# A change to a kernel

A Trainium2 kernel in raw Bass. Each change is traced through the code before it is run; then its result is given, and at the end why.

## The inputs

From the reference program:

~~~python
kernel_name = 'mk_early_fusion_embed_d1_tok_img768_r4_80bb74'
~~~

The reference program's inputs, by name, type and shape:

~~~text
x: float32 [32, 3, 96, 96]
x_txt: int32 [32, 32]
L0_tok_W: float32 [192, 3840]
L0_tok_b: float32 [192]
L0_tok_gamma: float32 [192]
L0_tok_beta: float32 [192]
L0_txt_weight: float32 [50257, 192]
L0_attn_qkv_w: float32 [576, 192]
L0_attn_qkv_b: float32 [576]
L0_attn_proj_w: float32 [192, 192]
L0_attn_proj_b: float32 [192]
L0_ffn_f_know: float32 [128, 192, 128]
L0_ffn_r_know: float32 [128, 128, 192]
L0_ffn_W_fk: float32 [192, 64]
L0_ffn_b_fk: float32 [64]
L0_ffn_W_rk: float32 [192, 64]
L0_ffn_b_rk: float32 [64]
L0_ffn_emb_fk: float32 [128, 64]
L0_ffn_emb_rk: float32 [128, 64]
~~~

## The kernel

This version passes the check below. Parts that the changes do not touch are left out, as marked.

~~~python
from contextlib import ExitStack
import numpy as np
import concourse.bass as bass
from concourse import mybir
F32 = mybir.dt.float32
BF16 = mybir.dt.bfloat16
I32 = mybir.dt.int32
U32 = mybir.dt.uint32
U16 = mybir.dt.uint16
ALU = mybir.AluOpType
ACT = mybir.ActivationFunctionType
AX = mybir.AxisListType
BATCH, CHANNELS, IMAGE, PATCH = 32, 3, 96, 16
D = 192
HALF = D // 2
# ... lines 16 to 19 left out
S = NPATCH + NTEXT
T = BATCH * S
# ... lines 22 to 30 left out
MARK = 3.0e38
# ... lines 32 to 59 stand in the diff
    with ctx:
        def sb(name, shape, dt=F32):
            return ctx.enter_context(nc.sbuf_tensor(name, shape, dt))
        sem = {}
        def S_(name):
            sem[name] = ctx.enter_context(nc.semaphore(name))
        def dram(name, shape, dt=F32):
# ... lines 67 to 74 stand in the diff
        ones_f = sb("ones_f", [P, P])
        upper_b = sb("upper_b", [P, P], BF16)
        ones_b = sb("ones_b", [P, P], BF16)
        upper_f = sb("upper_f", [P, P])
        upper_in = sb("upper_in", [P, P])
# ... lines 80 to 84 left out
        iota_e = sb("iota_e", [P, NE])
        iota_t = sb("iota_t", [P, max(SPILLS)])
        head_mask = sb("head_mask", [HALF, HH])
        early = sb("early", [P, 38 * D])
        wa = early[:, 0:16 * D].rearrange("p (s d) -> p s d", d=D)
        wl = early[:, 16 * D:24 * D].rearrange("p (s d) -> p s d", d=D)
# ... lines 91 to 110 stand in the diff
        tokT = sb("tokT", [HALF, 2, 4 * NPATCH])
# ... lines 112 to 134 left out
        srec = sb("srec", [S, HEADS])
# ... lines 136 to 142 stand in the diff
        t_q = sb("t_q", [P, P])
        t_e = sb("t_e", [P, 2, 2, NE])
# ... lines 145 to 151 stand in the diff
        idx = sb("idx", [P, NT, 2, 8], U32)
# ... lines 153 to 174 stand in the diff
        s_f = sb("s_f", [P, K4])
        s_i = sb("s_i", [P, 4, K4], I32)
        t_h = sb("t_h", [P, DEPTH, D])
# ... lines 178 to 189 stand in the diff
        turn_bank = [bank[0], bank[1], bank[6], bank[7]]
        ps_pred = bank[0:2]
        ps_true = bank[2:4]
        ps_front, ps_vp, ps_pt, ps_eo = bank[4], bank[5], bank[6], bank[7]
        for name in (
# ... lines 195 to 202 left out
            *[f"t_in{d}" for d in range(DEPTH)], "t_stat", "t_aggr", "t_eps", "t_rstd", "t_shift", "t_norm", "t_turn", "t_xt", "t_qmm",
# ... lines 204 to 214 stand in the diff
        block = ctx.enter_context(nc.Block())
        def own16(b, par):
            return b * 8 + (16 - 8 * par)
        def slots_of(eng, slot):
# ... lines 219 to 229 left out
        def is_static(b):
            return isinstance(b, int)
        def runs(b, lo, hi):
            return not is_static(b) or lo <= b <= hi
        def route_in_turn(step):
            for i in range(-3, NT):
                step(i)
        def part_of(i):
# ... lines 238 to 255 stand in the diff
            return j * (each // DEPTH) + (each - each // DEPTH * d)
        class Steps:
            def __init__(self, eng, name, per_tile):
                self.eng, self.sem, self.per, self.at, self.base = eng, sem[name], per_tile, per_tile, 0
            def start(self, i):
                assert self.at == self.per, self.at
                self.base, self.at = i * self.per, 0
            def done(self, ins):
                ins.then_inc(self.sem, 1)
                self.at += 1
            def wait(self):
                self.eng.wait_ge(self.sem, self.base + self.at)
# ... lines 268 to 271 left out
        def _(sp):
# ... lines 273 to 318 left out
            sp.wait_ge(sem["zeroed"], 2)
# ... lines 320 to 326 stand in the diff
                if runs(b, 0, BATCH - 1):
                    load_residual(b, par)
# ... lines 329 to 337 stand in the diff
                    load_images(quad(b, m, 2))
# ... lines 339 to 354 left out
            for i in range(DEPTH):
# ... lines 356 to 385 stand in the diff
                    sp.wait_ge(sem["summed2"], i - 1)
                sp.dma_start(t_h[:, i % 2, :], h1[i * P:(i + 1) * P, :]).then_inc(sem[f"res_in{i % 2}"], 16)
            def store_out(i):
                sp.wait_ge(sem["summed2"], i + 1)
                sp.dma_start(out_rows[i * P:(i + 1) * P, :], g_sum[:, i % DEPTH, :]).then_inc(sem[f"out_done{i % DEPTH}"], 16)
                if i + 2 < NT:
                    load_res(i + 2)
            def load_sums(g, n):
# ... lines 394 to 397 left out
                rows = slots_g[g][n * GROUP * P:(n + 1) * GROUP * P, :]
# ... lines 399 to 404 stand in the diff
                    sp.wait_ge(sem[f"spread{d}"], 16 * K4 * in_turn(d, end))
# ... lines 406 to 419 left out
        def _(pool):
# ... lines 421 to 525 left out
            def t_rstd(i):
# ... lines 527 to 530 left out
                nc.gpsimd.tensor_tensor(mv2[:, 1:2], mv2[:, 1:2], eps_col[:], ALU.add).then_inc(sem["t_eps"], 1)
# ... lines 532 to 534 left out
                nc.gpsimd.tensor_scalar(mv2[:, 3:4], mv2[:, 0:1], mv2[:, 2:3], -1.0, ALU.mult, ALU.mult).then_inc(sem["t_shift"], 1)
            def t_one_hot(i):
                if i >= 2:
                    pool.wait_ge(sem["t_pos"], i - 1)
# ... lines 539 to 547 stand in the diff
                nc.gpsimd.tensor_scalar(t_hot[:, i % 3], t_e[:, i % 2], MARK / 2, None, ALU.is_ge).then_inc(sem["t_hot"], 1)
# ... lines 549 to 554 left out
# ... lines 555 to 566 stand in the diff
                for k in range(K4):
                    nc.gpsimd.indirect_dma_start(g_in[:, i % DEPTH, k, 0:width], None, src,
                                                 bass.IndirectOffsetOnAxis(s_all[:, r - 1, i, k:k + 1], 0)).then_inc(sem[f"got{i % DEPTH}"], 16)
            def spread_sums(i):
                pool.wait_ge(sem["summed1"], i + 1)
# ... lines 572 to 597 stand in the diff
                for i in range(first, end):
                    fetch(2, i, slots_y[part_of(i)], D)
        @block.scalar
        def _(act):
            def copy_xt(b, par):
# ... lines 603 to 605 left out
                nc.scalar.activation(xnT[:, par], ps_front[0:HALF, 0:2 * S].rearrange("p (c s) -> p c s", c=2),
                                     ACT.Copy).then_inc(sem["xt_copied"], 1)
# ... lines 608 to 699 left out
            def t_query(i):
# ... lines 701 to 703 left out
                nc.scalar.activation(t_q[:], bank[1][:, 0:P], ACT.Identity, bias=rt_b[:, 0:1]).then_inc(sem["t_qd"], 1)
            def t_exped(i):
# ... lines 706 to 711 left out
# ... lines 712 to 718 stand in the diff
                if i + 3 < NT:
                    t_norm(i + 3)
                if i >= 0:
                    t_placed(i)
# ... lines 723 to 726 left out
# ... lines 727 to 748 stand in the diff
                d = j % DEPTH
                if j >= DEPTH:
                    act.wait_ge(sem[f"m_out{d}"], 16 * (in_turn(d, GROUPS) + j // DEPTH))
                for t in range(GROUP):
                    act.wait_ge(sem["m_mm1"], j * GROUP + t + 1)
                    nc.scalar.activation(m_y[:, d, t, :], bank[2 + t][:, 0:D], ACT.Copy).then_inc(sem["m_done1"], 1)
                act.wait_ge(sem["m_done1"], (j + 1) * GROUP)
                act.dma_start(slots_y[g][(j - FIRST_GROUP[g]) * GROUP * P:(j - FIRST_GROUP[g] + 1) * GROUP * P, :].rearrange("(p t) d -> p t d", p=P),
                              m_y[:, d]).then_inc(sem[f"m_out{d}"], 16)
# ... lines 758 to 761 left out
        def _(pe):
# ... lines 763 to 920 left out
            def t_logits(i):
# ... lines 922 to 925 left out
                nc.tensor.matmul(logits_of(i).rearrange("p r n -> p (r n)"), t_q[:], emb_t[:], start=True, stop=True).then_inc(sem["t_logit"], 1)
            def t_position(i):
                at = bank[3 + i % 2][:, 0:2 * NE]
                if i < NT:
                    pe.wait_ge(sem["t_hot"], i + 1)
# ... lines 931 to 937 stand in the diff
                if i < NT:
                    last = nc.tensor.matmul(at, upper_b[:], t_hot[:, i % 3].rearrange("p r n -> p (r n)"), start=(i == 0), stop=True)
# ... lines 940 to 951 left out
# ... lines 952 to 998 stand in the diff
                    pe.wait_ge(sem[f"h_in{d}"], 16 * (j // DEPTH + 1))
                if j >= 1:
                    pe.wait_ge(sem["m_xt1"], (j - 1) * GROUP + t + 1)
                nc.tensor.transpose(turn_bank[t][:, 0:P], m_h[:, d, t, :], ident[:]).then_inc(sem["m_turn1"], 1)
            def multiply_second(j, t, matrices, spill):
                pe.wait_ge(sem["m_xt1"], j * GROUP + t + 1)
                if j >= 1:
# ... lines 1006 to 1014 stand in the diff
                for t in range(0, GROUP, AHEAD):
                    for ahead in range(t + AHEAD, t + 2 * AHEAD):
                        if ahead < GROUP:
                            turn_second(j, ahead)
                        elif j + 1 < stop:
# ... lines 1020 to 1026 stand in the diff
                for jj in range(PART_GROUPS[g]):
# ... lines 1028 to 1038 stand in the diff
            def plain():
                dve.sem_inc(sem["dve_steps"], 1)
# ... lines 1041 to 1072 left out
            def take8(b, par, r):
                base = 16 * b + 4 * r
# ... lines 1075 to 1198 left out
                    dve.wait_ge(sem["t_hot"], i - 1)
# ... lines 1200 to 1202 left out
            def t_step(i):
# ... lines 1204 to 1209 left out
                if 0 <= i + 1 < NT:
# ... lines 1211 to 1243 stand in the diff
            steps.wait()
            nc.vector.sem_inc(sem["tiles_known"], 1)
# ... lines 1246 to 1256 stand in the diff
                                                          ALU.is_equal, ALU.mult, accum_out=s_f[:, k:k + 1])
                st.done(last)
                st.wait()
                st.done(nc.vector.scalar_tensor_tensor(s_i[:, 0], idf[:, i, r], float(size), s_f[:], ALU.mult, ALU.add))
                st.wait()
# ... lines 1262 to 1264 left out
                st.wait()
# ... lines 1266 to 1272 left out
            nc.vector.tensor_reduce(e_sum[:], e_all[:], AX.X, ALU.add).then_inc(sem["t_weights"], 1)
            dve.wait_ge(sem["t_exped"], NT)
            dve.wait_ge(sem["t_weights"], 3)
            nc.vector.scalar_tensor_tensor(z_all[:], z_all[:], 1e-8, e_sum[:], ALU.mult, ALU.add).then_inc(sem["t_weights"], 1)
            dve.wait_ge(sem["t_weights"], 4)
            nc.vector.reciprocal(e_sum[:], z_all[:]).then_inc(sem["t_weights"], 1)
# ... lines 1279 to 1303 stand in the diff
                d = i % DEPTH
                st.start(i)
                dve.wait_ge(sem[f"got{d}"], 16 * K4 * (i // DEPTH + 1 + (in_turn(d) if r == 2 else 0)))
                if i >= DEPTH:
                    dve.wait_ge(sem[f"spread{d}"], 16 * K4 * (i // DEPTH)) if r == 1 else dve.wait_ge(sem[f"out_done{d}"], 16 * (i // DEPTH))
                elif r == 2:
                    dve.wait_ge(sem[f"spread{d}"], 16 * K4 * in_turn(d))
                for k in range(K4):
# ... lines 1312 to 1316 left out
                    ins = nc.vector.scalar_tensor_tensor(g_sum[:, d, 0:width], g_in[:, d, k, 0:width], w,
# ... lines 1318 to 1322 left out
                if r == 2:
                    st.wait()
                    dve.wait_ge(sem[f"res_in{i % 2}"], 16 * (i // 2 + 1))
                    nc.vector.tensor_tensor(g_sum[:, d, :], g_sum[:, d, :], t_h[:, i % 2, :], ALU.add).then_inc(sem["summed2"], 1)
# ... lines 1327 to 1346 stand in the diff
        "w_qkv", "qk_bias", "row_vec", "w_proj", "f_know", "r_know", "w_route", "route_bias", "emb"]
def lay_out(x, x_txt, L0_tok_W, L0_tok_b, L0_tok_gamma, L0_tok_beta, L0_txt_weight, L0_attn_qkv_w,
# ... lines 1349 to 1365 left out
    rows = lambda *v: np.broadcast_to(np.stack(v)[None], (P, len(v), D))
# ... lines 1367 to 1393 left out
~~~

## The check

Each version is built for the chip and then run in the instruction-level simulator with its race detector on. The run must end, and the outputs must be finite and agree with the reference within bounds. A version can fail by a data race, a semaphore race, a deadlock, NaN or inf, wrong values, a read of memory that it has not written, or a refusal by the build. The simulator fills memory that was never written with NaN and refuses most reads of bytes that still belong to an earlier tile. The race detector takes semaphore waits and drains, with what follows from them, as order. Queue order serves between TensorE's matmuls and transposes, except in the row-tile case below; on another engine it does not order a compute instruction's write after an earlier compute instruction's read, whatever the distance. It also counts as data races, when nothing orders them, two engines on one PSUM bank and 32-partition quadrant, reads included; two matmuls from different row tiles of one tiling mode into one bank and quadrant; and two Pool instructions in which different Q7 cores both read or both write the same 16 partitions, the cores being counted from each operand's start partition. A wait on an engine's compute instruction covers its earlier compute instructions. Most reads of SBUF or PSUM bytes last written under another tensor's name are refused, padding included.

## Change 1, to the kernel above

~~~diff
--- before.py
+++ after.py
@@ -32,28 +32,26 @@
 NE, R, DS, K4 = 128, 128, 64, 4
 P = 128
 NT = T // P
-SPILL = T * K4 // P
-TILES = SPILL + NE
-SLOTS = TILES * P
 HALVED = P // 2
-PARTS = ((0, 7), (7, NT))
-SPILLS = (SPILL,) + tuple((end - first) * P * K4 // HALVED for first, end in PARTS)
-SPILL_AT = (0, SPILLS[0], SPILLS[0] + SPILLS[1])
-PART_ROWS = ((NE + SPILLS[1]) * HALVED, (NE + SPILLS[2]) * HALVED)
+PARTS = ((0, 9), (9, NT))
+SPILLS = tuple((end - first) * P * K4 // HALVED for first, end in PARTS for r in range(2))
+SPILL_AT = tuple(sum(SPILLS[:q]) for q in range(4))
+PART_ROWS = tuple((NE + SPILLS[2 * g]) * HALVED for g in range(2))
 PT = HEADS * (HD + 1)
 FIRST, LAST = 4, 24
 N_ZERO = 28
-ZERO_W = TILES * D // N_ZERO
+ZERO_X = tuple(-(-n // (P * 7)) * 7 * D // N_ZERO for n in PART_ROWS)
 ZERO_G = tuple(-(-n // (P * 7)) * 7 * R // N_ZERO for n in PART_ROWS)
 GROUP = 4
-GROUPS = TILES // GROUP
-MAIN = NE // GROUP
-PART_GROUPS = (PART_ROWS[0] // (GROUP * P), PART_ROWS[1] // (GROUP * P))
+PART_GROUPS = tuple(n // (GROUP * P) for n in PART_ROWS)
 PART_MAIN = NE * HALVED // (GROUP * P)
 FIRST_GROUP = (0, PART_GROUPS[0])
+GROUPS = sum(PART_GROUPS)
 DEPTH = 4
 AHEAD = 2
-R_CHUNK = 8
+CHUNK = 8
+CHUNKS = NE // CHUNK
+LATE = 13
 def build(nc, a_x, l_x, text_ids, w_shift_a, w_shift_l, w_mid_a, w_mid_l, tok_vec, tok_bias, vocab,
           w_qkv, qk_bias, row_vec, w_proj, f_know, r_know, w_route, route_bias, emb, out):
     ctx = ExitStack()
@@ -67,8 +65,8 @@
             return nc.dram_tensor(name, shape, dt, kind="Internal").ap()
         h0 = dram("h0", [T, D])
         h1 = dram("h1", [T, D])
-        slots_x = dram("slots_x", [SLOTS, D])
-        slots_h = dram("slots_h", [SLOTS, R])
+        slots_x = [dram(f"slots_x{g}", [ZERO_X[g] * N_ZERO * P // D, D]) for g in range(2)]
+        slots_h = [dram(f"slots_h{g}", [PART_ROWS[g], R]) for g in range(2)]
         slots_g = [dram(f"slots_g{g}", [ZERO_G[g] * N_ZERO * P // R, R]) for g in range(2)]
         slots_y = [dram(f"slots_y{g}", [PART_ROWS[g], D]) for g in range(2)]
         ident = sb("ident", [P, P])
@@ -91,20 +89,24 @@
         wma = early[:, 24 * D:28 * D].rearrange("p (s d) -> p s d", d=D)
         wml = early[:, 28 * D:30 * D].rearrange("p (s d) -> p s d", d=D)
         text = early[:, 30 * D:38 * D].rearrange("p (s d) -> p s d", d=D)
-        m_w = early[:, 0:DEPTH * GROUP * 2 * P].rearrange("p (g t f) -> p g t f", g=DEPTH, t=GROUP)
-        m_x = early[:, DEPTH * GROUP * 2 * P:DEPTH * GROUP * (2 * P + D)].rearrange("p (g t f) -> p g t f", g=DEPTH, t=GROUP)
+        m_x = early[:, 0:DEPTH * GROUP * D].rearrange("p (g t f) -> p g t f", g=DEPTH, t=GROUP)
+        m_h = early[:, 0:DEPTH * GROUP * R].rearrange("p (g t f) -> p g t f", g=DEPTH, t=GROUP)
+        xn_from = DEPTH * GROUP * D
+        xn_all = early[:, xn_from:xn_from + NT * D].rearrange("p (i d) -> p i d", d=D)
+        g_in = early[:, xn_from:xn_from + DEPTH * K4 * D].rearrange("p (g k d) -> p g k d", g=DEPTH, k=K4)
+        g_sum = early[:, xn_from + NT * D:xn_from + (NT + DEPTH) * D].rearrange("p (g d) -> p g d", d=D)
+        w_rt = sb("w_rt", [HALF, 2, P])
+        rt_b = sb("rt_b", [P, 1])
+        emb_t = sb("emb_t", [P, 2 * NE])
+        shared_from = (nc.sbuf_base + 31) // 32 * 32
         tok_row = sb("tok_row", [P, 2, D])
         tok_b = sb("tok_b", [HALF, 2])
         qkv = sb("qkv", [HALF, 2, 3 * D])
         qk_b = sb("qk_b", [HALF, 4])
         row_b = sb("row_b", [P, 2, D])
         wp = sb("wp", [HALF, 2, D])
-        w_rt = sb("w_rt", [HALF, 2, P])
-        rt_b = sb("rt_b", [P, 1])
         emb_n = sb("emb_n", [P, 2, DS])
-        emb_t = sb("emb_t", [P, 2 * NE])
-        shared_from = nc.sbuf_base
-        zero = sb("zero", [P, ZERO_W])
+        zero = sb("zero", [P, max(ZERO_X)])
         ids = sb("ids", [P, 8], I32)
         xa = sb("xa", [P, 4, HALO, HALO])
         xl = sb("xl", [P, 4, HALO, HALO // 2])
@@ -136,7 +138,11 @@
         pT = sb("pT", [S, 2, HH * S])
         oT = sb("oT", [HALF, 2, S])
         h1b = sb("h1b", [S, 2, D])
-        xn_all = sb("xn_all", [P, NT, D])
+        emb_s = sb("emb_s", [P, 2, DS])
+        emb_m = sb("emb_m", [P, 8])
+        late_from = shared_from + LATE * CHUNK * 2 * R * 4
+        assert nc.sbuf_base <= late_from
+        sb("pad", [P, (late_from - nc.sbuf_base) // 4])
         t_stat = sb("t_stat", [P, 2, 8])
         t_mv = sb("t_mv", [P, 2, 4])
         t_xT = sb("t_xT", [HALF, 2, P])
@@ -145,7 +151,7 @@
         t_junk = sb("t_junk", [P, 2, 2, NE])
         t_hot = sb("t_hot", [P, 3, 2, NE], BF16)
         t_seen = sb("t_seen", [P, 2, 2, NE], BF16)
-        seen_before = sb("seen_before", [P, NE], BF16)
+        seen_before = sb("seen_before", [P, 2, NE], BF16)
         top = sb("top", [P, NT, 2, 8])
         t_four = sb("t_four", [P, 2, 2, 8])
         t_nm = sb("t_nm", [P, NT, 2])
@@ -153,22 +159,20 @@
         e_all = sb("e_all", [P, NT, 2, K4])
         e_sum = sb("e_sum", [P, NT, 2])
         z_all = sb("z_all", [P, NT, 2])
-        count = sb("count", [P, 3, NE])
-        emb_s = sb("emb_s", [P, 2, DS])
-        emb_m = sb("emb_m", [P, 8])
-        ntile_i = sb("ntile_i", [P, 6], I32)
-        ntile = sb("ntile", [P, 3])
-        ntile_b = sb("ntile_b", [P, 3, NE])
-        ends = sb("ends", [P, 3])
+        count = sb("count", [P, 4, NE])
+        ntile_i = sb("ntile_i", [P, 2, 4], I32)
+        ntile = sb("ntile", [P, 4])
+        ntile_b = sb("ntile_b", [P, 4, NE])
+        ends = sb("ends", [P, 4])
         ended = sb("ended", [P, sum(SPILLS)])
-        shared_from = (shared_from + 31) // 32 * 32
-        pad = NE * D * 4 - (nc.sbuf_base - shared_from)
-        if pad > 0:
-            sb("pad", [P, pad // 4 + 8])
+        shared_size = NE * 2 * R * 4
+        assert nc.sbuf_base <= shared_from + shared_size, (nc.sbuf_base, shared_from + shared_size)
+        sb("rest", [P, (shared_from + shared_size - nc.sbuf_base) // 4 + 8])
+        f_all = nc.alloc_sbuf_tensor_at("f_all", [P, NE, 2 * R], F32, offset=shared_from)
         r_all = nc.alloc_sbuf_tensor_at("r_all", [P, NE, D], F32, offset=shared_from)
-        place = sb("place", [P, NT, 2, NE])
+        place = sb("place", [P, 2, NT, NE])
         idf = sb("idf", [P, NT, 2, K4])
-        base = sb("base", [P, 3, NE])
+        base = sb("base", [P, 4, NE])
         s_at = sb("s_at", [P, NE])
         s_over = sb("s_over", [P, NE])
         s_hit = sb("s_hit", [P, K4, NE])
@@ -178,12 +182,8 @@
         weights = sb("weights", [P, NT, 2, K4])
         tile_e = sb("tile_e", [P, sum(SPILLS)], I32)
         s_all = sb("s_all", [P, 2, NT, K4], I32)
-        g_in = m_x
-        g_sum = sb("g_sum", [P, DEPTH, D])
-        m_xT = sb("m_xT", [P, GROUP, 2 * P])
-        m_quarters = m_xT[:].rearrange("p t (q s) -> p t q s", q=4)
-        m_halves = m_quarters[:, :, 0:4:3, :]
-        m_h = sb("m_h", [P, DEPTH, GROUP, R])
+        m_xT = place[:, 0].rearrange("p i n -> p (i n)")[:, 0:GROUP * 8 * HALVED].rearrange("p (t c s) -> p t c s", t=GROUP, c=2)
+        m_halves = m_xT.rearrange("p t c (q s) -> p t c q s", q=4)[:, :, :, 0:4:3, :]
         m_y = sb("m_y", [P, DEPTH, GROUP, D])
         m_yh = m_y[:].rearrange("p g t f -> p (g t f)")[:, 0:DEPTH * GROUP * R].rearrange("p (g t f) -> p g t f", g=DEPTH, t=GROUP)
         bank = [ctx.enter_context(nc.psum_tensor(f"bank{i}", [P, 512], F32)) for i in range(8)]
@@ -204,11 +204,11 @@
             "t_qd", "t_logit", "t_peak", "t_index", "t_marked", "t_exped", "t_hot", "t_seen", "t_pos", "t_placed",
             "t_weights", "fresh", "base_steps",
             "base_products", "tiles_known",
-            "halves_cleared", "slot_steps0", "slot_steps1", "slots_known0", "slots_known1", "sent0", "sent1",
+            "weights_known", "halves_cleared", "f_in0", "f_in1", "slot_steps0", "slot_steps1", "slots_known0", "slots_known1", "sent0", "sent1",
             *[f"got{d}" for d in range(DEPTH)], "sum_steps1", "sum_steps2", "summed1", "summed2",
             *[f"spread{d}" for d in range(DEPTH)], "r_in",
             "res_in0", "res_in1", *[f"out_done{d}" for d in range(DEPTH)], "pool_steps",
-            *[f"{n}{d}" for d in range(DEPTH) for n in ("m_in", "h_in", "m_out", "m_over", "m_w")],
+            *[f"{n}{d}" for d in range(DEPTH) for n in ("m_in", "h_in", "m_out")],
             *[f"{n}{r}" for r in range(2) for n in ("m_turn", "m_xt", "m_mm", "m_done")],
         ):
             S_(name)
@@ -238,18 +238,15 @@
             return 0 if i < PARTS[0][1] else 1
         def own(i, par, each):
             return i * (each // 2) + (each - each // 2 * par)
-        def groups_of(eng, body):
-            for j in range(DEPTH):
-                body(j, j % DEPTH, False)
-            with eng.Fori(DEPTH, MAIN - 2 * DEPTH + 1, DEPTH) as j:
-                for d in range(DEPTH):
-                    body(j + d, d, False)
-            for j in range(MAIN - DEPTH, MAIN + DEPTH):
-                body(j, j % DEPTH, j >= MAIN)
-            with eng.Fori(MAIN + DEPTH, GROUPS - DEPTH, DEPTH) as j:
-                for d in range(DEPTH):
-                    body(j + d, d, True)
-            body(GROUPS - 1, (GROUPS - 1) % DEPTH, True)
+        def first_order(g):
+            main = list(range(PART_MAIN))
+            spill = list(range(PART_MAIN, PART_GROUPS[g]))
+            return main + spill if g == 0 else spill + main
+        def matrix_numbers(eng, q, jj):
+            at = SPILL_AT[q] + (jj - PART_MAIN) * 2 * GROUP
+            return nc.values_load_multi_w_load_instructions(
+                tile_e[0:1, at:at + 2 * GROUP], engines=[eng], min_val=0, max_val=NE - 1,
+                skip_runtime_bounds_check_because="tile_e is a count of matrices, cut off at NE - 1")[1]
         def in_turn(d, n=NT):
             return len(range(d, n, DEPTH))
         def own_d(j, d, each):
@@ -320,7 +317,7 @@
             def store_h1(b, par):
                 sp.wait_ge(sem["h1_done"], b + 1)
                 sp.dma_start(h1[bass.ds(b * S, S), :], h1b[:, par, :]).then_inc(sem[f"h1_out{par}"], 16)
-            slots_flat = slots_x.rearrange("(p s) d -> p (s d)", p=P)
+            slots_x_flat = [rows.rearrange("(p s) d -> p (s d)", p=P) for rows in slots_x]
             slots_g_flat = [rows.rearrange("(p s) d -> p (s d)", p=P) for rows in slots_g]
             def slot(b, m):
                 par = m % 2
@@ -329,9 +326,8 @@
                 if par == 0 and runs(b, 0, BATCH - 4):
                     load_h0(b + 3, 1)
                 if runs(b, 2, BATCH - 3):
-                    sp.dma_start(slots_flat[:, bass.ds((b - 2) * ZERO_W, ZERO_W)], zero[:]).then_inc(sem["slots_zeroed"], 16)
-                    for g, width in enumerate(ZERO_G):
-                        sp.dma_start(slots_g_flat[g][:, bass.ds((b - 2) * width, width)], zero[:, 0:width]).then_inc(sem["slots_zeroed"], 16)
+                    for rows, width in zip(slots_x_flat + slots_g_flat, ZERO_X + ZERO_G):
+                        sp.dma_start(rows[:, bass.ds((b - 2) * width, width)], zero[:, 0:width]).then_inc(sem["slots_zeroed"], 16)
                 if runs(b, 3, BATCH + 1):
                     store_h1(b - 3, 1 - par)
                 if m == 0 and runs(b, 0, BATCH - 12):
@@ -356,30 +352,41 @@
                 load_h1(i)
             for par in range(2):
                 sp.wait_ge(sem[f"h1_out{par}"], 16 * (BATCH // 2))
+            def load_f(c):
+                sp.dma_start(f_all[0:HALF, c * CHUNK:(c + 1) * CHUNK, :],
+                             f_know[:, c * CHUNK:(c + 1) * CHUNK, :]).then_inc(sem["f_in0" if c < LATE else "f_in1"], 16)
+            sp.wait_ge(sem["slots_zeroed"], 4 * 16 * N_ZERO)
             for i in range(DEPTH, NT):
                 load_h1(i)
-            def load_spill(matrices, rows, j, d):
-                numbers = nc.values_load_multi_w_load_instructions(
-                    tile_e[0:1, bass.ds((j - MAIN) * GROUP, GROUP)], engines=[mybir.EngineType.SP], min_val=0, max_val=NE - 1,
-                    skip_runtime_bounds_check_because="tile_e is a count of matrices, cut off at NE - 1")[1]
-                for t, e in enumerate(numbers):
-                    sp.dma_start(m_w[0:rows, d, t:t + 1, 0:matrices.shape[2]],
-                                 matrices[:, bass.ds(e, 1), :]).then_inc(sem[f"m_over{d}"], 16)
-            def load_first(j, d, spill):
-                if not is_static(j) or j >= DEPTH:
-                    sp.wait_ge(sem["m_mm0"], (j - DEPTH + 1) * GROUP)
-                if spill:
-                    load_spill(f_know, HALF, j, d)
-                else:
-                    sp.dma_start(m_w[0:HALF, d, :, :], f_know[:, bass.ds(j * GROUP, GROUP), :]).then_inc(sem[f"m_w{d}"], 16)
+                load_f(i - DEPTH)
+            sp.wait_ge(sem["weights_known"], 1)
             sp.wait_ge(sem["tiles_known"], 1)
-            groups_of(sp, load_first)
-            sp.wait_ge(sem["slots_known0"], NT)
-            sp.wait_ge(sem["sent0"], 16 * K4 * 9)
-            sp.wait_ge(sem["sent1"], 16 * K4 * 8)
-            sp.wait_ge(sem["m_mm0"], TILES)
-            for e in range(0, NE, R_CHUNK):
-                sp.dma_start(r_all[:, e:e + R_CHUNK, :], r_know[:, e:e + R_CHUNK, :]).then_inc(sem["r_in"], 16)
+            for c in range(LATE, CHUNKS):
+                load_f(c)
+            def load_rows(g, n):
+                j = FIRST_GROUP[g] + n
+                d = j % DEPTH
+                if j >= DEPTH:
+                    sp.wait_ge(sem["m_turn0"], (j - DEPTH + 1) * GROUP)
+                at = first_order(g)[n] * GROUP * P
+                sp.dma_start(m_x[:, d], slots_x[g][at:at + GROUP * P, :].rearrange("(p t) d -> p t d", p=P)).then_inc(sem[f"m_in{d}"], 16)
+            def load_r(c):
+                last_use = -(-(c + 1) * CHUNK * D // (CHUNK * 2 * R)) - 1
+                sp.wait_ge(sem["m_mm0"], (FIRST_GROUP[1] + PART_GROUPS[1] - PART_MAIN + last_use + 1) * GROUP)
+                sp.dma_start(r_all[:, c * CHUNK:(c + 1) * CHUNK, :], r_know[:, c * CHUNK:(c + 1) * CHUNK, :]).then_inc(sem["r_in"], 16)
+            for g, (first, end) in enumerate(PARTS):
+                sp.wait_ge(sem[f"sent{g}"], 16 * K4 * (end - first))
+                for n in range(DEPTH):
+                    load_rows(g, n)
+                chunk = 0
+                for n in range(PART_GROUPS[g]):
+                    if n + DEPTH < PART_GROUPS[g]:
+                        load_rows(g, n + DEPTH)
+                    while g == 1 and chunk < CHUNKS and n > PART_GROUPS[1] - PART_MAIN + -(-(chunk + 1) * CHUNK * D // (CHUNK * 2 * R)) - 1:
+                        load_r(chunk)
+                        chunk += 1
+            for c in range(chunk, CHUNKS):
+                load_r(c)
             out_rows = out.rearrange("b s d -> (b s) d")
             def load_res(i):
                 if i >= 2:
@@ -399,6 +406,7 @@
                 sp.dma_start(m_h[:, d], rows.rearrange("(p t) d -> p t d", p=P)).then_inc(sem[f"h_in{d}"], 16)
             load_res(0)
             load_res(1)
+            sp.wait_ge(sem["m_turn0"], GROUPS * GROUP)
             for g, (first, end) in enumerate(PARTS):
                 sp.wait_ge(sem["summed1"], end)
                 for d in range(DEPTH):
@@ -539,9 +547,8 @@
                 if i >= 1:
                     pool.wait_ge(sem["t_hot"], i)
                     if i == PARTS[1][0]:
-                        nc.gpsimd.tensor_tensor(seen_before[:], t_seen[:, (i - 1) % 2, 1], t_hot[:, (i - 1) % 3, 1], ALU.add)
-                        nc.gpsimd.memset(t_seen[:, i % 2, 1], 0.0)
-                        nc.gpsimd.tensor_tensor(t_seen[:, i % 2, 0], t_seen[:, (i - 1) % 2, 0], t_hot[:, (i - 1) % 3, 0], ALU.add).then_inc(sem["t_seen"], 1)
+                        nc.gpsimd.tensor_tensor(seen_before[:], t_seen[:, (i - 1) % 2], t_hot[:, (i - 1) % 3], ALU.add)
+                        nc.gpsimd.memset(t_seen[:, i % 2], 0.0).then_inc(sem["t_seen"], 1)
                     else:
                         nc.gpsimd.tensor_tensor(t_seen[:, i % 2], t_seen[:, (i - 1) % 2], t_hot[:, (i - 1) % 3], ALU.add).then_inc(sem["t_seen"], 1)
                 pool.wait_ge(sem["t_marked"], i + 1)
@@ -555,12 +562,12 @@
             pool.wait_ge(sem["t_hot"], NT)
             pool.wait_ge(sem["t_pos"], NT - 1)
             nc.gpsimd.tensor_tensor(t_seen[:, NT % 2], t_seen[:, (NT - 1) % 2], t_hot[:, (NT - 1) % 3], ALU.add).then_inc(sem["t_seen"], 1)
-            pool.wait_ge(sem["slots_zeroed"], 3 * 16 * N_ZERO)
+            pool.wait_ge(sem["slots_zeroed"], 4 * 16 * N_ZERO)
             for i in range(NT):
                 pool.wait_ge(sem["slots_known0"], i + 1)
                 for k in range(K4):
-                    nc.gpsimd.indirect_dma_start(slots_x, bass.IndirectOffsetOnAxis(s_all[:, 0, i, k:k + 1], 0),
-                                                 xn_all[:, i, :], None).then_inc(sem[f"sent{i % 2}"], 16)
+                    nc.gpsimd.indirect_dma_start(slots_x[part_of(i)], bass.IndirectOffsetOnAxis(s_all[:, 0, i, k:k + 1], 0),
+                                                 xn_all[:, i, :], None).then_inc(sem[f"sent{part_of(i)}"], 16)
             def fetch(r, i, src, width):
                 if i >= DEPTH:
                     pool.wait_ge(sem[f"summed{r}"], i - DEPTH + 1)
@@ -572,26 +579,16 @@
                 for k in range(K4):
                     nc.gpsimd.indirect_dma_start(slots_g[part_of(i)], bass.IndirectOffsetOnAxis(s_all[:, 1, i, k:k + 1], 0),
                                                  g_sum[:, i % DEPTH, 0:R], None).then_inc(sem[f"spread{i % DEPTH}"], 16)
-            def load_rows(j, d):
-                if not is_static(j) or j >= DEPTH:
-                    pool.wait_ge(sem["m_turn0"], (j - DEPTH + 1) * GROUP)
-                nc.gpsimd.dma_start(m_x[:, d], slots_x[bass.ds(j * (GROUP * P), GROUP * P), :].rearrange(
-                    "(p t) d -> p t d", p=P)).then_inc(sem[f"m_in{d}"], 16)
-            pool.wait_ge(sem["sent0"], 16 * K4 * 9)
-            pool.wait_ge(sem["sent1"], 16 * K4 * 8)
-            for d in range(DEPTH):
-                load_rows(d, d)
-            with pool.Fori(DEPTH, GROUPS - DEPTH, DEPTH) as j:
+            for g, (first, end) in enumerate(PARTS):
+                pool.wait_ge(sem[f"sent{g}"], 16 * K4 * (end - first))
+            for g, (first, end) in enumerate(PARTS):
                 for d in range(DEPTH):
-                    load_rows(j + d, d)
-            load_rows(GROUPS - 1, (GROUPS - 1) % DEPTH)
-            for d in range(DEPTH):
-                pool.wait_ge(sem[f"m_out{d}"], 16 * in_turn(d, GROUPS))
-            for i in range(NT):
-                fetch(1, i, slots_h, R)
-                if i >= 1:
-                    spread_sums(i - 1)
-            spread_sums(NT - 1)
+                    pool.wait_ge(sem[f"m_out{d}"], 16 * in_turn(d, FIRST_GROUP[g] + PART_GROUPS[g]))
+                for i in range(first, end):
+                    fetch(1, i, slots_h[g], R)
+                    if i > first:
+                        spread_sums(i - 1)
+                spread_sums(end - 1)
             for g, (first, end) in enumerate(PARTS):
                 for d in range(DEPTH):
                     pool.wait_ge(sem[f"m_out{d}"], 16 * (in_turn(d, GROUPS) + in_turn(d, FIRST_GROUP[g] + PART_GROUPS[g])))
@@ -712,7 +709,7 @@
                 last.then_inc(sem["t_exped"], 1)
             def t_placed(i):
                 act.wait_ge(sem["t_pos"], i + 1)
-                nc.scalar.activation(place[:, i], bank[3 + i % 2][:, 0:2 * NE].rearrange("p (r n) -> p r n", r=2), ACT.Copy).then_inc(sem["t_placed"], 1)
+                nc.scalar.activation(place[:, :, i], bank[3 + i % 2][:, 0:2 * NE].rearrange("p (r n) -> p r n", r=2), ACT.Copy).then_inc(sem["t_placed"], 1)
             def t_step(i):
                 if 0 <= i + 2 < NT:
                     t_turned(i + 2)
@@ -727,22 +724,20 @@
             route_in_turn(t_step)
             act.wait_ge(sem["t_weights"], 1)
             nc.scalar.activation(e_all[:], e_all[:], ACT.Exp).then_inc(sem["t_weights"], 1)
-            def keep_first(j, d):
-                if not is_static(j) or j >= DEPTH:
-                    act.wait_ge(sem[f"m_out{d}"], own_d(j - DEPTH, d, 16))
+            def keep_first(g, n):
+                j = FIRST_GROUP[g] + n
+                d = j % DEPTH
+                if j >= DEPTH:
+                    act.wait_ge(sem[f"m_out{d}"], 16 * (j // DEPTH))
                 for t in range(GROUP):
                     act.wait_ge(sem["m_mm0"], j * GROUP + t + 1)
                     nc.scalar.activation(m_yh[:, d, t, :], bank[2 + t][:, 0:R], ACT.Copy).then_inc(sem["m_done0"], 1)
                 act.wait_ge(sem["m_done0"], (j + 1) * GROUP)
-                act.dma_start(slots_h[bass.ds(j * (GROUP * P), GROUP * P), :].rearrange("(p t) d -> p t d", p=P),
-                              m_yh[:, d]).then_inc(sem[f"m_out{d}"], 16)
-            for j in range(DEPTH):
-                keep_first(j, j)
-            with act.Fori(DEPTH, GROUPS - 2 * DEPTH, DEPTH) as j:
-                for d in range(DEPTH):
-                    keep_first(j + d, d)
-            for j in range(GROUPS - DEPTH - 1, GROUPS):
-                keep_first(j, j % DEPTH)
+                at = first_order(g)[n] * GROUP * P
+                act.dma_start(slots_h[g][at:at + GROUP * P, :].rearrange("(p t) d -> p t d", p=P), m_yh[:, d]).then_inc(sem[f"m_out{d}"], 16)
+            for g in range(2):
+                for n in range(PART_GROUPS[g]):
+                    keep_first(g, n)
             for d in range(DEPTH):
                 act.wait_ge(sem[f"m_out{d}"], 16 * in_turn(d, GROUPS))
             def keep_second(g, j):
@@ -931,7 +926,7 @@
                 if i >= 2:
                     pe.wait_ge(sem["t_placed"], i - 1)
                 if i == NT:
-                    nc.tensor.matmul(bank[3 + NT % 2][:, 2 * NE:3 * NE], ones_b[:], seen_before[:], start=True, stop=True)
+                    nc.tensor.matmul(bank[3 + NT % 2][:, 2 * NE:4 * NE], ones_b[:], seen_before[:].rearrange("p r n -> p (r n)"), start=True, stop=True)
                 if i >= 1:
                     pe.wait_ge(sem["t_seen"], i)
                     last = nc.tensor.matmul(at, ones_b[:], t_seen[:, i % 2].rearrange("p r n -> p (r n)"), start=True, stop=(i == NT))
@@ -952,47 +947,61 @@
             pe.wait_ge(sem["base_steps"], 1)
             pe.wait_ge(sem["t_exped"], NT)
             pe.wait_ge(sem["t_placed"], NT)
-            for q, part in enumerate((0, 2, 1)):
+            for q, part in enumerate((2, 3, 0, 1)):
                 last = nc.tensor.transpose(bank[0][:, q * P:(q + 1) * P], count[:, part, :], ident[:])
             last.then_inc(sem["base_products"], 1)
-            pe.wait_ge(sem["base_steps"], 7)
-            for q in range(3):
+            pe.wait_ge(sem["base_steps"], 5)
+            for q in range(4):
                 last = nc.tensor.matmul(bank[1][:, q * NE:(q + 1) * NE], ntile_b[:, q, :], upper_f[:], start=True, stop=True)
             last.then_inc(sem["base_products"], 1)
-            nc.tensor.matmul(bank[6][:, 0:3], upper_in[:], ntile[:], start=True, stop=True).then_inc(sem["base_products"], 1)
-            pe.wait_ge(sem["base_steps"], 13)
+            nc.tensor.matmul(bank[6][:, 0:4], upper_in[:], ntile[:], start=True, stop=True).then_inc(sem["base_products"], 1)
+            pe.wait_ge(sem["base_steps"], 11)
             nc.tensor.matmul(bank[3][:, 0:sum(SPILLS)], ones_f[:], ended[:], start=True, stop=True).then_inc(sem["base_products"], 1)
-            def turn_first(j, d, t, spill):
+            def turn_first(j, t):
+                d = j % DEPTH
                 if t == 0:
-                    pe.wait_ge(sem[f"m_in{d}"], own_d(j, d, 16))
-                    if spill:
-                        pe.wait_ge(sem[f"m_over{d}"], own_d(j - MAIN, d, 16 * GROUP))
-                    else:
-                        pe.wait_ge(sem[f"m_w{d}"], own_d(j, d, 16))
-                if not is_static(j) or j >= 1:
+                    pe.wait_ge(sem[f"m_in{d}"], 16 * (j // DEPTH + 1))
+                if j >= 1:
                     pe.wait_ge(sem["m_xt0"], (j - 1) * GROUP + t + 1)
                 for c in range(2):
                     last = nc.tensor.transpose(turn_bank[t][0:HALF, c * P:(c + 1) * P], m_x[:, d, t, c:D:2], ident[:])
                 last.then_inc(sem["m_turn0"], 1)
-            def multiply_first(j, d, t):
+            def multiply_first(j, t, matrices, spill):
                 pe.wait_ge(sem["m_xt0"], j * GROUP + t + 1)
-                if not is_static(j) or j >= 1:
+                if j >= 1:
                     pe.wait_ge(sem["m_done0"], (j - 1) * GROUP + t + 1)
-                for c in range(2):
-                    last = nc.tensor.matmul(bank[2 + t][:, 0:R], m_xT[0:HALF, t, c * P:(c + 1) * P],
-                                            m_w[0:HALF, d, t, c * R:(c + 1) * R], start=(c == 0), stop=(c == 1))
+                for h, matrix in enumerate(matrices):
+                    for c in range(2):
+                        if spill:
+                            last = nc.tensor.matmul(bank[2 + t][:, 0:R], m_xT[0:HALF, t, c, h * P:(h + 1) * P], matrix[:, c * R:(c + 1) * R],
+                                                    start=(h == 0 and c == 0), stop=(h == 1 and c == 1))
+                        else:
+                            last = nc.tensor.matmul(bank[2 + t][h * HALVED:(h + 1) * HALVED, 0:R], m_halves[0:HALF, t, c, h, :],
+                                                    matrix[:, c * R:(c + 1) * R], start=(c == 0), stop=(c == 1))
                 last.then_inc(sem["m_mm0"], 1)
-            def first_product(j, d, spill):
-                for t in range(GROUP):
-                    if t + AHEAD < GROUP:
-                        turn_first(j, d, t + AHEAD, spill)
-                    elif not (is_static(j) and j == GROUPS - 1):
-                        turn_first(j + 1, (d + 1) % DEPTH, t + AHEAD - GROUP, spill or (is_static(j) and j == MAIN - 1))
-                    multiply_first(j, d, t)
+            def first_product(g, n, matrices, spill):
+                j = FIRST_GROUP[g] + n
+                for t in range(0, GROUP, AHEAD):
+                    for ahead in range(t + AHEAD, t + 2 * AHEAD):
+                        if ahead < GROUP:
+                            turn_first(j, ahead)
+                        elif n + 1 < PART_GROUPS[g]:
+                            turn_first(j + 1, ahead - GROUP)
+                    for now in range(t, t + AHEAD):
+                        multiply_first(j, now, matrices[2 * now:2 * now + 2], spill)
             pe.wait_ge(sem["tiles_known"], 1)
-            for t in range(AHEAD):
-                turn_first(0, 0, t, False)
-            groups_of(pe, first_product)
+            pe.wait_ge(sem["f_in0"], 16 * LATE)
+            for g in range(2):
+                for t in range(AHEAD):
+                    turn_first(FIRST_GROUP[g], t)
+                for n, jj in enumerate(first_order(g)):
+                    if g == 0 and jj == LATE:
+                        pe.wait_ge(sem["f_in1"], 16 * (CHUNKS - LATE))
+                    if jj < PART_MAIN:
+                        matrices = [f_all[0:HALF, jj * 2 * GROUP + e, :] for e in range(2 * GROUP)]
+                    else:
+                        matrices = [f_all[0:HALF, bass.ds(e, 1), :].squeeze(1) for e in matrix_numbers(mybir.EngineType.PE, 2 * g, jj)]
+                    first_product(g, n, matrices, jj >= PART_MAIN)
             def turn_second(j, t):
                 d = j % DEPTH
                 if t == 0:
@@ -1006,9 +1015,9 @@
                     pe.wait_ge(sem["m_done1"], (j - 1) * GROUP + t + 1)
                 for h, matrix in enumerate(matrices):
                     if spill:
-                        last = nc.tensor.matmul(bank[2 + t][:, 0:D], m_xT[:, t, h * P:(h + 1) * P], matrix, start=(h == 0), stop=(h == 1))
+                        last = nc.tensor.matmul(bank[2 + t][:, 0:D], m_xT[:, t, 0, h * P:(h + 1) * P], matrix, start=(h == 0), stop=(h == 1))
                     else:
-                        last = nc.tensor.matmul(bank[2 + t][h * HALVED:(h + 1) * HALVED, 0:D], m_halves[:, t, h, :], matrix, start=True, stop=True)
+                        last = nc.tensor.matmul(bank[2 + t][h * HALVED:(h + 1) * HALVED, 0:D], m_halves[:, t, 0, h, :], matrix, start=True, stop=True)
                 last.then_inc(sem["m_mm1"], 1)
             def second_product(g, j, matrices, spill):
                 stop = FIRST_GROUP[g] + PART_GROUPS[g]
@@ -1020,7 +1029,8 @@
                             turn_second(j + 1, ahead - GROUP)
                     for now in range(t, t + AHEAD):
                         multiply_second(j, now, matrices[2 * now:2 * now + 2], spill)
-            pe.wait_ge(sem["r_in"], 16 * (NE // R_CHUNK))
+            pe.wait_ge(sem["m_done0"], GROUPS * GROUP)
+            pe.wait_ge(sem["r_in"], 16 * (NE // CHUNK))
             for g in range(2):
                 for t in range(AHEAD):
                     turn_second(FIRST_GROUP[g], t)
@@ -1028,11 +1038,7 @@
                     if jj < PART_MAIN:
                         matrices = [r_all[:, jj * 2 * GROUP + e, :] for e in range(2 * GROUP)]
                     else:
-                        at = SPILL_AT[1 + g] + (jj - PART_MAIN) * 2 * GROUP
-                        numbers = nc.values_load_multi_w_load_instructions(
-                            tile_e[0:1, at:at + 2 * GROUP], engines=[mybir.EngineType.PE], min_val=0, max_val=NE - 1,
-                            skip_runtime_bounds_check_because="tile_e is a count of matrices, cut off at NE - 1")[1]
-                        matrices = [r_all[:, bass.ds(e, 1), :].squeeze(1) for e in numbers]
+                        matrices = [r_all[:, bass.ds(e, 1), :].squeeze(1) for e in matrix_numbers(mybir.EngineType.PE, 2 * g + 1, jj)]
                     second_product(g, FIRST_GROUP[g] + jj, matrices, jj >= PART_MAIN)
         @block.vector
         def _(dve):
@@ -1211,33 +1217,29 @@
                     t_indices(i + 1)
                     t_marks(i + 1)
             route_in_turn(t_step)
-            steps = Steps(dve, "base_steps", 16)
+            steps = Steps(dve, "base_steps", 14)
             steps.start(0)
             dve.wait_ge(sem["t_pos"], NT + 1)
-            steps.done(nc.vector.tensor_copy(count[:], bank[3 + NT % 2][:, 0:3 * NE].rearrange("p (r n) -> p r n", r=3)))
+            steps.done(nc.vector.tensor_copy(count[:], bank[3 + NT % 2][:].rearrange("p (q n) -> p q n", q=4)))
             nc.vector.tensor_copy(idf[:], idx[:, :, :, 0:K4])
             nc.vector.tensor_tensor(e_all[:], top[:, :, :, 0:K4], top[:, :, :, 0:1].to_broadcast([P, NT, 2, K4]), ALU.subtract).then_inc(sem["t_weights"], 1)
             dve.wait_ge(sem["base_products"], 1)
-            totals = bank[0][:, 0:3 * P:P]
-            steps.done(nc.vector.tensor_scalar(ntile_i[:, 0:1], totals[:, 0:1], float(P - 1), None, ALU.add))
-            steps.done(nc.vector.tensor_scalar(ntile_i[:, 1:3], totals[:, 1:3], float(HALVED - 1), None, ALU.add))
+            steps.done(nc.vector.tensor_scalar(ntile_i[:, 0], bank[0][:, 0:4 * P:P], float(HALVED - 1), None, ALU.add))
             steps.wait()
-            steps.done(nc.vector.tensor_scalar(ntile_i[:, 3:4], ntile_i[:, 0:1], 7, None, ALU.logical_shift_right))
-            steps.done(nc.vector.tensor_scalar(ntile_i[:, 4:6], ntile_i[:, 1:3], 6, None, ALU.logical_shift_right))
+            steps.done(nc.vector.tensor_scalar(ntile_i[:, 1], ntile_i[:, 0], 6, None, ALU.logical_shift_right))
             steps.wait()
-            steps.done(nc.vector.tensor_scalar(ntile[:], ntile_i[:, 3:6], -1.0, 0.0, ALU.add, ALU.max))
+            steps.done(nc.vector.tensor_scalar(ntile[:], ntile_i[:, 1], -1.0, 0.0, ALU.add, ALU.max))
             steps.wait()
-            steps.done(nc.vector.tensor_copy(ntile_b[:], ntile[:].unsqueeze(2).to_broadcast([P, 3, NE])))
+            steps.done(nc.vector.tensor_copy(ntile_b[:], ntile[:].unsqueeze(2).to_broadcast([P, 4, NE])))
             dve.wait_ge(sem["base_products"], 2)
-            steps.done(nc.vector.tensor_tensor(base[:], bank[1][:, 0:3 * NE].rearrange("p (r n) -> p r n", r=3),
-                                               iota_e[:].unsqueeze(1).to_broadcast([P, 3, NE]), ALU.subtract))
+            steps.done(nc.vector.tensor_tensor(base[:], bank[1][:].rearrange("p (q n) -> p q n", q=4),
+                                               iota_e[:].unsqueeze(1).to_broadcast([P, 4, NE]), ALU.subtract))
             dve.wait_ge(sem["base_products"], 3)
-            nc.vector.tensor_copy(ends[:], bank[6][:, 0:3])
+            nc.vector.tensor_copy(ends[:], bank[6][:, 0:4])
             steps.wait()
-            steps.done(nc.vector.tensor_scalar(base[:, 0], base[:, 0], float(P), float(P * (NE - 1)), ALU.mult, ALU.add))
-            steps.done(nc.vector.tensor_scalar(base[:, 1:3], base[:, 1:3], float(HALVED), float(HALVED * (NE - 1)), ALU.mult, ALU.add))
+            steps.done(nc.vector.tensor_scalar(base[:], base[:], float(HALVED), float(HALVED * (NE - 1)), ALU.mult, ALU.add))
             steps.wait()
-            for q in range(3):
+            for q in range(4):
                 steps.done(nc.vector.tensor_scalar(ended[:, SPILL_AT[q]:SPILL_AT[q] + SPILLS[q]], iota_t[:, 0:SPILLS[q]], ends[:, q:q + 1], None, ALU.is_ge))
             dve.wait_ge(sem["base_products"], 4)
             steps.done(nc.vector.tensor_scalar(tile_e[:], bank[3][:, 0:sum(SPILLS)], float(NE - 1), None, ALU.min))
@@ -1246,11 +1248,11 @@
             slot_steps = [Steps(dve, f"slot_steps{r}", 6) for r in range(2)]
             def find_slots(r, i):
                 st = slot_steps[r]
-                q, size = (1 + part_of(i), HALVED) if r else (0, P)
+                q, size = 2 * part_of(i) + r, HALVED
                 st.start(i)
-                st.done(nc.vector.scalar_tensor_tensor(s_over[:], place[:, i, r], float(size), base[:, q], ALU.is_ge, ALU.mult))
+                st.done(nc.vector.scalar_tensor_tensor(s_over[:], place[:, r, i], float(size), base[:, q], ALU.is_ge, ALU.mult))
                 st.wait()
-                st.done(nc.vector.tensor_tensor(s_at[:], s_over[:], place[:, i, r], ALU.add))
+                st.done(nc.vector.tensor_tensor(s_at[:], s_over[:], place[:, r, i], ALU.add))
                 st.wait()
                 for k in range(K4):
                     last = nc.vector.scalar_tensor_tensor(s_hit[:, k, :], iota_e[:], idf[:, i, r, k:k + 1], s_at[:],
@@ -1279,25 +1281,21 @@
             dve.wait_ge(sem["t_weights"], 5)
             nc.vector.tensor_tensor(weights[:], e_all[:], e_sum[:].unsqueeze(3).to_broadcast([P, NT, 2, K4]), ALU.mult).then_inc(sem["t_weights"], 1)
             dve.wait_ge(sem["t_weights"], 6)
+            nc.vector.sem_inc(sem["weights_known"], 1)
+            nc.vector.memset(m_xT, 0.0).then_inc(sem["halves_cleared"], 1)
+            dve.wait_ge(sem["halves_cleared"], 1)
             def turned_first(j):
                 for t in range(GROUP):
                     dve.wait_ge(sem["m_turn0"], j * GROUP + t + 1)
-                    if not is_static(j) or j >= 1:
+                    if j >= 1:
                         dve.wait_ge(sem["m_mm0"], (j - 1) * GROUP + t + 1)
-                    nc.vector.tensor_copy(m_xT[0:HALF, t, :], turn_bank[t][0:HALF, 0:2 * P]).then_inc(sem["m_xt0"], 1)
-            turned_first(0)
-            with dve.Fori(1, GROUPS - DEPTH + 1, DEPTH) as j:
-                for d in range(DEPTH):
-                    turned_first(j + d)
-            dve.wait_ge(sem["m_mm0"], GROUPS * GROUP)
-            nc.vector.memset(m_xT[:], 0.0).then_inc(sem["halves_cleared"], 1)
-            dve.wait_ge(sem["halves_cleared"], 1)
+                    nc.vector.tensor_copy(m_halves[0:HALF, t], turn_bank[t][0:HALF, 0:2 * P].rearrange("p (c h s) -> p c h s", c=2, h=2)).then_inc(sem["m_xt0"], 1)
             def turned_second(j):
                 for t in range(GROUP):
                     dve.wait_ge(sem["m_turn1"], j * GROUP + t + 1)
                     if j >= 1:
                         dve.wait_ge(sem["m_mm1"], (j - 1) * GROUP + t + 1)
-                    nc.vector.tensor_copy(m_halves[:, t], turn_bank[t][:, 0:P].rearrange("p (h s) -> p h s", h=2)).then_inc(sem["m_xt1"], 1)
+                    nc.vector.tensor_copy(m_halves[:, t, 0], turn_bank[t][:, 0:P].rearrange("p (h s) -> p h s", h=2)).then_inc(sem["m_xt1"], 1)
             sums = [None, Steps(dve, "sum_steps1", K4 - 1), Steps(dve, "sum_steps2", K4)]
             def sum_back(r, i, width):
                 st = sums[r]
@@ -1327,20 +1325,22 @@
             def first_sums(i):
                 find_slots(1, i)
                 sum_back(1, i, R)
-            def beside(g, tiles, step):
+            def beside(turned, g, tiles, step):
                 done = 0
                 for n in range(PART_GROUPS[g]):
-                    turned_second(FIRST_GROUP[g] + n)
+                    turned(FIRST_GROUP[g] + n)
                     while done < len(tiles) and (done + 1) * PART_GROUPS[g] <= (n + 1) * len(tiles):
                         step(tiles[done])
                         done += 1
                 assert done == len(tiles)
             def output(i):
                 sum_back(2, i, D)
-            for i in range(*PARTS[0]):
-                first_sums(i)
-            beside(0, range(*PARTS[1]), first_sums)
-            beside(1, range(*PARTS[0]), output)
+            for n in range(PART_GROUPS[0]):
+                turned_first(n)
+            beside(turned_first, 1, range(*PARTS[0]), first_sums)
+            dve.wait_ge(sem["m_mm0"], GROUPS * GROUP)
+            beside(turned_second, 0, range(*PARTS[1]), first_sums)
+            beside(turned_second, 1, range(*PARTS[0]), output)
             for i in range(*PARTS[1]):
                 output(i)
 _INS = ["a_x", "l_x", "text_ids", "w_shift_a", "w_shift_l", "w_mid_a", "w_mid_l", "tok_vec", "tok_bias", "vocab",
~~~

### Trace

**1. Hunks in order.**
- Constants: PARTS becomes (0,9),(9,17), with four spill lists and a per-part ZERO_X, plus CHUNK, CHUNKS and LATE.
- DRAM: slots_x and slots_h are split per part.
- SBUF: m_h, xn_all and g_sum become views of `early`, as m_x and g_in already were. A shared area takes tok_row up to `ended`, then f_all and r_all.
- m_xT becomes a view of `place[:, 0]`.
- Semaphores weights_known, f_in0 and f_in1 are added; m_over and m_w go.
- SP: four zeroing DMAs per slot, load_f, load_rows and load_r.
- Pool: seen_before covers both ranks, scatter is per part, and fetch/spread is per part.
- ACT: place layout, keep_first. PE: four counts, first product from f_all.
- DVE: base arithmetic, turned_first, and the order of beside.

**2. Constants.** `sent0` at 16·K4·9 and `sent1` at 16·K4·8 give NT = 17. SPILLS = (72,72,64,64), sum 272; SPILL_AT = (0,72,144,208). PART_ROWS = 12800 and 12288; PART_GROUPS = 25 and 24; GROUPS = 49; PART_MAIN = 16. ZERO_X = 720 and 672. 720·28 = 20160 words per partition is 13440 rows, above 12800. Zeroing raises 4·16·28, which both waits name.

**3. Late part of the shared area.** t_stat to `ended`: 64+32+1024+512+2048+2048+1536+1024+512+1088+1088+128+136+544+136+136+2048+32+16+2048+16+1088 = 17304 bytes. The room is 3·8192 = 24576, so the second assert holds. The first assert needs the left-out attention tensors below 106496 bytes, and that total cannot be formed here.

**4. Total space.** Visible tensors: about 3.4 KB of constants, early 29184, w_rt/rt_b/emb_t about 2.1 KB, shared 131104, place 17408, idf to t_h about 9.3 KB, weights/tile_e/s_all 2176, m_y 12288. That is near 207,000 of about 212,992 usable bytes. Five constants (lines 80 to 84) are unseen; at 512 bytes each they add 2560. It fits, though not by much.

**5. Does load_f overwrite something still in use?** Chunks 0..12 end at shared_from + 13·8192 = late_from, so router tensors are untouched. SP first passes both `h1_out` waits and `slots_zeroed`, which cover attention tensors and `zero`. w_rt, rt_b and emb_t moved out of the area. emb_s and emb_m moved in; their users are left out. Chunks 13..15 cover t_* , e_all, count and ended, and come after `weights_known` and `tiles_known`. The first is raised after DVE waits t_weights 6, past t_exped NT and every routing read. idf, base, place, t_h and weights lie beyond the area.

**6. Views of early.** xn_all is words 3072..6336, g_in 3072..6144, g_sum 6336..7104 of 7296. Could a fetch overwrite xn_all under a scatter? Pool waits on both `sent` totals before its first fetch. m_h overlaps m_x; `sp.wait_ge(sem["m_turn0"], GROUPS * GROUP)` precedes load_sums. All carry one tensor name, so no foreign-name read arises. xn_all over wl and text is written by ACT after its last attention work, which follows PE's token products.

**7. Counts.** At i = 9 seen_before takes t_seen plus t_hot, then t_seen[1] is cleared. Pool's earlier read of t_seen[1] at i = 8 needs order: `pool.wait_ge(sem["t_hot"], i)` waits on t_hot 9, a Pool instruction after that read. PE's read of it at position 7 is behind t_pos; the exact wait is `t_pos` i-1 = 8. PE reads seen_before at i = 17, after waiting t_seen 9 and higher. Bank 4 columns 0:256 hold part 1 and 256:512 part 0. The second `start=True` clears bits, not data, as the Trainium skill's PSUM page states, so columns 256:512 survive. Order (2,3,0,1) yields q = 2g+r, matching find_slots.

**8. base_steps.** count 1, sum 2, shift 3, ntile 4, ntile_b 5, base 6, scale 7, ended 8..11, tile_e 12. PE's waits 5 and 11 match. Steps is told 14; the assert fires only in a later start, and base is 0, so waits stay right. The old code likewise had 14 against 16, and none is restarted.

**9. m_xT.** 4·2·256 = 2048 of 2176 words. The memset follows find_slots(0,·); each place read is followed by `st.wait()`. find_slots(1) reads `place[:, 1]` only. DVE waits halves_cleared before writing quarters 0 and 3. The h=0 spill operand is data then zero, h=1 zero then data, so four accumulating matmuls give two experts. Non-spill outputs lie in partitions 0-63 and 64-127; each `start=(c == 0)` clears only its own quadrants.

**10. First product feed.** Each m_in{d} load from j = 4 waits m_turn0 (j-3)·4, after PE's previous wait on that semaphore, so two loads never share it in flight. jj = 13 waits f_in1 at 48; f_in0 is 208 for 13 chunks. Part 0 spill follows main, so all matrices are present. tile_e offsets run 0..71 and 144..207.

**11. load_r.** Part 1 does spill at n = 0..7, then main. Chunk c=0 frees after last_use 0: m_mm0 ≥ (25+8+1)·4. c=15 gives last_use 11, wait 45·4 and n > 19, inside the loop. r bytes 6144(c+1) never pass f chunk last_use. SP issues load_rows(n+4) first, so PE can reach the awaited count.

**12. Circular waits?** Pool's first fetch needs m_out for 25 groups, independent of DVE beyond turned_first(24). PE does not turn group 25 inside group 24. DVE then alternates first_sums 0..8 with 24 groups. spread_sums(i-1) follows fetch(i), and sum i=4 needs spread of tile 0, issued after fetch(1). Part 1 fetches need all 49 groups, which DVE finishes before turned_second. load_sums(0) needs summed1 9, already reached; load_sums(1) needs 17, reached in the next beside. No cycle appears.

**13. m_out, banks.** keep_first waits 16·(j//4) before storing, so Pool's wait at in_turn(d,25) cannot be met by later stores. Bank 2+t at the second product follows `m_done0` 196; turned_second follows m_mm0 196. Slot row order inside a 512-row group sits in left-out lines shared by both ranks, and both products use the same "(p t)" layout.

**14. Weighing.** No printed line gives a fault. The riskiest access is r_all loaded over f_all while PE still multiplies, closed by the m_mm0 wait in load_r. The remaining doubt is space in unseen lines and emb_s/emb_m users. The forecast is a pass.

Verdict before the run: it passes the check (chance of passing: 81 in 100).

### Result

The version passed the check. It also gave the right result on a Trainium2 chip.

## Why change 1 passed

A near version failed with a data race:

~~~text
PsumBankConflict: PSUM bank conflict (core 0): PE WRITE(bank2) and the earlier Activation READ(bank2) both use PSUM bank 2, partitions 0-31, and nothing orders them: the earlier instruction is Activation instruction #856 and engine PE is only synchronized with Activation instructions through #854.
Prior Instruction I-3832 : ACT Activation wait:S[m_mm0]>=193 out=[dt.float32@m_y_set:[[3072, 128], [1, 128]]] in=[dt.float32@bank2_set:[[512, 128], [1, 128]], 0, 1, 0] func=ActivationFunctionType.Copy  update:S[m_done0]++1
[cut]
~~~

From that version to this one:

~~~diff
--- before.py
+++ after.py
@@ -1030,4 +1030,5 @@
                     for now in range(t, t + AHEAD):
                         multiply_second(j, now, matrices[2 * now:2 * now + 2], spill)
+            pe.wait_ge(sem["m_done0"], GROUPS * GROUP)
             pe.wait_ge(sem["r_in"], 16 * (NE // CHUNK))
             for g in range(2):
@@ -1338,4 +1339,5 @@
                 turned_first(n)
             beside(turned_first, 1, range(*PARTS[0]), first_sums)
+            dve.wait_ge(sem["m_mm0"], GROUPS * GROUP)
             beside(turned_second, 0, range(*PARTS[1]), first_sums)
             beside(turned_second, 1, range(*PARTS[0]), output)
~~~

The likeliest break is the hand-over from the first to the second product. ACT's `keep_first` reads bank `2 + t`, and `multiply_second` writes the same banks, yet for `j` = 0 it has no wait on ACT.

`multiply_first` on group 48 waits at most for `m_done0` 47·4+4 = 192. The message's read waits `S[m_mm0]>=193` = 48·4+0+1, so it is group 48, `t` = 0, in bank 2. The message does not name the PE write, but in the printed code the only PE writes to bank 2 after group 48's product are those of `multiply_second`, and the first is `multiply_second(0, 0)`.

Before the change, Pool waited for every group's `m_out` ahead of any `fetch`, so `summed1` and `h_in` carried that order. Now Pool waits only for part 0's 25 groups, `load_sums` for part 0 needs `summed1` 9, and `load_r` waits at most for `m_mm0` 180. None covers ACT's last reads.

`pe.wait_ge(sem["m_done0"], GROUPS * GROUP)` waits for 196 and closes this. The rule comes from the check and the message: two engines on one bank and quadrant need order. The Trainium skill's PSUM page calls it a hardware error.

The other differing line, DVE's `m_mm0` wait, guards `m_xT`; by the check's rule DVE's `m_turn1` wait already covers earlier PE matmuls, so it is likely spare. Either line alone: not run.

The trace in hindsight. Step 13 decided it: "Bank 2+t at the second product follows `m_done0` 196", which is 49·4. It did not show that the new part-wise Pool wait had removed the older order, and step 14 ranked the `r_all` load as riskiest instead.

Step 4's "idf to t_h about 9.3 KB" is false: 544+2048+512+512+2048+16+64+3072 = 8816 bytes, so the visible total is near 206,500. Step 6's "xn_all over wl and text" is incomplete: words 3072..6336 also cover `wma` and `wml`. Step 5's "moved out of the area" and "moved in" misstate the diff: `w_rt`, `rt_b` and `emb_t` already came before the old `shared_from`, and `emb_s` and `emb_m` already came after it. The diff moves `shared_from` ahead of `tok_row` and puts `emb_s` and `emb_m` below `late_from`.

Steps 3, 4, 5 and 6 leaned on left-out lines (attention tensors, constants, `emb_s`/`emb_m` users, the writer of `xn_all`). The pass settles space and those users.

To carry over. When a phase is split into parts and a wait for all groups becomes a wait per part, check that the next phase's first writes to shared PSUM banks still wait for the other engine's last reads. Per-iteration waits guarded by `if j >= 1` do not cover that first trip.
